# Pairwise bilinear embedding interactions and dense features through a small perceptron

A Trainium2 kernel in raw Bass, and a series of changes to it. Each change is traced through the code, then its result is given.

The batch of 1024 runs as eight tiles of 128 rows, and each tile as the 32 blocks of `PLAN`, 16 straight and 16 turned. GpSimd gathers 32 embedding fields per tile into one of two `emb` buffers; PE transposes them through `u_ps` slots and VectorE copies them into `emb_t`. For each block PE multiplies `emb_t` with `k_sb` into one of three two-bank `u_ps` slots, and VectorE multiplies the slot by the partner fields into the `prod_s` or `prod_t` ring. Straight products are summed by ScalarE and VectorE, turned ones by PE with `pick_sb`, and the perceptron of one tile runs among the blocks of the next, that of the last tile after its own blocks. `slot_filled` and `slot_emptied` count slot uses in the order of `slot_uses()`, and further semaphores order the rings, the gathers and the perceptron steps.

## The inputs

The reference program's inputs, by name, type and shape:

~~~text
dense_ctx: float32 [1024, 16]
ids: int32 [1024, 32]
tbl_0: float32 [12500, 64]
tbl_1: float32 [125000, 64]
tbl_2: float32 [1000, 64]
tbl_3: float32 [12500, 64]
tbl_4: float32 [12500, 64]
tbl_5: float32 [125000, 64]
tbl_6: float32 [12500, 64]
tbl_7: float32 [125000, 64]
tbl_8: float32 [1000, 64]
tbl_9: float32 [1000, 64]
tbl_10: float32 [1000, 64]
tbl_11: float32 [1000, 64]
tbl_12: float32 [1250, 64]
tbl_13: float32 [1000, 64]
tbl_14: float32 [1250, 64]
tbl_15: float32 [12500, 64]
tbl_16: float32 [1250, 64]
tbl_17: float32 [1000, 64]
tbl_18: float32 [12500, 64]
tbl_19: float32 [1250, 64]
tbl_20: float32 [12500, 64]
tbl_21: float32 [12500, 64]
tbl_22: float32 [1250, 64]
tbl_23: float32 [1000, 64]
tbl_24: float32 [1250, 64]
tbl_25: float32 [1250, 64]
tbl_26: float32 [1000, 64]
tbl_27: float32 [1000, 64]
tbl_28: float32 [1000, 64]
tbl_29: float32 [1000, 64]
tbl_30: float32 [1000, 64]
tbl_31: float32 [1000, 64]
W_top1: float32 [512, 512]
b_top1: float32 [512]
W_top2: float32 [512, 256]
b_top2: float32 [256]
W_top3: float32 [256, 1]
L0_rec_kernel: float32 [64, 496, 64]
~~~

## The kernel

This version passes the check below.

~~~python
from contextlib import ExitStack
from dataclasses import dataclass
import numpy as np
import concourse.bass as bass
from concourse import mybir
F32 = mybir.dt.float32
I32 = mybir.dt.int32
ALU = mybir.AluOpType
ACT = mybir.ActivationFunctionType
AX_X = mybir.AxisListType.X
P = 128
FIELDS = 32
EMBED = 64
BATCH = 1024
DENSE = 16
HID1, HID2 = 512, 256
TILES = BATCH // P
PAIRS = FIELDS * (FIELDS - 1) // 2
HALVES = 2
SLOTS = 8
BANK = SLOTS * EMBED
GROUPS = 4
GROUP = FIELDS // GROUPS
GROUP_PAIRS = GROUP // 2
@dataclass(frozen=True)
class Work:
    lower: tuple
    upper: tuple
    products: tuple
    slots: int = SLOTS
    def pieces(self):
        both = [(0, *p) for p in self.lower], [(1, *p) for p in self.upper]
        return [p for k in range(2) for side in both for p in side[k:k + 1]]
def full(m, c):
    return Work(((m, 0, SLOTS),), ((m, 0, SLOTS),), ((0, SLOTS, SLOTS * c, SLOTS * c),))
def own_first(g):
    m, f = GROUP_PAIRS * g, GROUP * g
    return Work(((m + 1, 0, 3), (m + 2, 3, 4)), ((m + 1, 0, 2), (m + 2, 2, 5)),
                ((0, 2, f, f), (2, 1, f + 3, f + 4), (3, 4, f, f)), 7)
def own_last(g):
    m, f = GROUP_PAIRS * g, GROUP * g
    return Work(((m, 0, 1), (m + 3, 1, 6)), ((m + 3, 0, 7),), ((0, 1, f + 1, f + 6), (1, 6, f, f)), 7)
def plan_blocks():
    def fulls(m):
        return [full(m, c) for c in range(m // GROUP_PAIRS)]
    blocks = [
        own_first(0), own_last(0), *fulls(4), *fulls(5), *fulls(6), own_first(1), *fulls(7), own_last(1),
        *fulls(8), *fulls(9), *fulls(10), own_first(2), *fulls(11), own_last(2),
        *fulls(12), *fulls(13), *fulls(14), own_first(3), *fulls(15)[:2], own_last(3), *fulls(15)[2:]]
    order = "SSSTTSSSTSSTTTST" "TSTSSSTTTSTSTTST"
    plan = list(zip(blocks, [kind == "T" for kind in order], strict=True))
    assert all(len(b.products) == 1 for b, turned in plan if turned)
    return plan
PLAN = plan_blocks()
BLOCKS = [b for b, _ in PLAN]
TURNED = [t for _, t in PLAN]
NB = len(BLOCKS)
NT = sum(TURNED)
NS = NB - NT
K_AT = [EMBED * sum(b.slots for b in BLOCKS[:n]) for n in range(NB + 1)]
T_INDEX = [sum(TURNED[:n]) for n in range(NB)]
S_INDEX = [n - T_INDEX[n] for n in range(NB)]
TURNED_AT = [n for n in range(NB) if TURNED[n]]
FIRST_PARTS = [(0, 4), (4, 6), (6, 8), (8, 10), (10, 12), (12, 14), (14, 16)]
SECOND_PARTS = [(0, 4), (4, 8), (8, 12), (12, 16)]
PARTS = [(0, 8), (8, 12), (12, 16)]
def parts_of(t):
    return (FIRST_PARTS, SECOND_PARTS)[t] if t < 2 else PARTS
def part_of(parts, n):
    return next(p for p, (_, stop) in enumerate(parts) if max(piece[0] for piece in BLOCKS[n].lower) < stop)
LOW = SLOTS // 2
ON_DVE = 4
USLOTS = 3
SRING = 5
TRING = 13
EMBS = 2
GATHER_AT = [
    ("u", 9), ("u", 10), ("u", 12), ("mlp", 2), ("u", 13), ("u", 14), ("u", 15), ("u", 17), ("u", 18), ("mlp", 3),
    ("u", 19), ("u", 21), ("u", 22), ("pick", 0), ("pick", 3), ("u", 24), ("u", 26), ("pick", 4), ("pick", 7),
    ("u", 28), ("u", 29), ("u", 31), ("pick", 10)]
OWN_GATHER_AT = [
    ("u", 0), ("u", 1), ("u", 3), ("pick", 15), ("u", 4), ("u", 5), ("u", 6), ("u", 8), ("mlp", 0)]
FIRST_GATHERS = {10: ("turn", 0), 12: ("u", 0), 14: ("u", 1), 16: ("turn", 1), 18: ("u", 2), 20: ("u", 3),
                 21: ("turn", 2), 22: ("u", 4), 23: ("u", 5), 24: ("u", 6), 25: ("turn", 3), 26: ("u", 7),
                 27: ("u", 8), 28: ("u", 9), 29: ("turn", 4), 30: ("u", 10), 31: ("u", 11)}
SECOND_GATHERS = [
    ("u", 12), ("u", 13), ("u", 14), ("u", 15), ("turn", 5), ("u", 16), ("u", 17), ("u", 18), ("u", 19), ("u", 20),
    ("turn", 6), ("u", 21), ("u", 22), ("u", 24), ("u", 25), ("pick", 1), ("u", 26), ("u", 27), ("pick", 5),
    ("u", 28), ("u", 29), ("u", 30), ("u", 31)]
assert len(GATHER_AT) + len(OWN_GATHER_AT) == FIELDS and len(SECOND_GATHERS) == len(GATHER_AT)
def gather_step(t, f):
    early = f < len(GATHER_AT)
    tile, step = (t - 1, GATHER_AT[f]) if early else (t, OWN_GATHER_AT[f - len(GATHER_AT)])
    return tile, step
def places(n):
    b = BLOCKS[n]
    found = []
    for half, side in enumerate((b.lower, b.upper)):
        with_k = {at + d: 2 * m + half for m, at, w in side for d in range(w)}
        other = {p[0] + d: p[2 + half] + d for p in b.products for d in range(p[1])}
        found += [(half * SLOTS + s, with_k[s], other[s]) for s in range(b.slots)]
    return found
def act_slots(n):
    return [s for s, _, _ in places(n)][:HALVES * BLOCKS[n].slots - ON_DVE]
ACT_COLUMN = [sum(len(act_slots(k)) for k in range(n) if not TURNED[k]) for n in range(NB)]
ON_ACT = sum(len(act_slots(n)) for n in range(NB) if not TURNED[n])
STRAIGHT = ON_ACT + NS * ON_DVE
S_CHUNKS = (STRAIGHT + DENSE) // P
T_CHUNKS = NT * HALVES * SLOTS // P
CHUNKS = S_CHUNKS + T_CHUNKS
QUAD = 32
PICK = T_CHUNKS * P
assert (STRAIGHT + DENSE) % P == 0 and (NT * HALVES * SLOTS) % P == 0 and CHUNKS == 4
def sum_place(b, half, d):
    return d % T_CHUNKS, QUAD * (half * HALVES + d // T_CHUNKS), b
def pair_row(i, j):
    i, j = min(i, j), max(i, j)
    return i * (2 * FIELDS - i - 1) // 2 + j - i - 1
def w1_rows():
    rows = [None] * (T_CHUNKS * P)
    for n in range(NB):
        if TURNED[n]:
            for s, j, i in places(n):
                chunk, quad, place = sum_place(T_INDEX[n], s // SLOTS, s % SLOTS // 2)
                rows[chunk * P + quad + 2 * place + s % 2] = pair_row(i, j)
    straight = [n for n in range(NB) if not TURNED[n]]
    rows += [pair_row(i, j) for n in straight for s, i, j in places(n) if s in act_slots(n)]
    rows += [pair_row(i, j) for n in straight for s, i, j in places(n) if s not in act_slots(n)]
    return rows + list(range(PAIRS, PAIRS + DENSE))
K_PER_LOAD = 2
K_WITH_PART = [4, 6, 8, 10, 12, 14, 16]
FIRST_TURN_AT = {0: 0, 2: 1, 4: 2, 7: 3, 10: 4, 16: 5, 21: 6}
EARLY_TURN_AT = 27
FIRST_EARLY_TURN_AT = 28
SECOND_TURN_AT = {0: 1, 5: 2, 12: 3}
TURN_AT = {3: 1, 12: 2}
def own_turns(t):
    return SECOND_TURN_AT if t == 1 else TURN_AT
def early_turn(t, n):
    return t + 1 < TILES and n == (EARLY_TURN_AT if t else FIRST_EARLY_TURN_AT)
def slot_uses():
    uses = []
    for t in range(TILES):
        for n in range(NB):
            if t == 0 and n in FIRST_TURN_AT:
                uses.append(("turn", 0, FIRST_TURN_AT[n]))
            uses.append(("u", t, n))
            if t > 0 and n in own_turns(t):
                uses.append(("turn", t, own_turns(t)[n]))
            if early_turn(t, n):
                uses.append(("turn", t + 1, 0))
    return uses
SLOT_USE = {use: at for at, use in enumerate(slot_uses())}
def used(t, n):
    return SLOT_USE["u", t, n] + 1
def turned(t, n):
    return SLOT_USE["turn", t, part_of(parts_of(t), n)] + 1
assert all(turned(t, n) < used(t, n) for t in range(TILES) for n in range(NB))
PORTION = NT // 4
LATE_SPREAD_AT, HIDDEN1_AT, LATE_HIDDEN1_AT, HIDDEN2_AT, SUMS_AT, LATE_SUMS_AT, SPREAD_AT = 3, 8, 12, 18, 23, 27, 31
LAST_SPREAD_AT = 29
PICKS_AT = [SUMS_AT, LATE_SUMS_AT, SPREAD_AT, LATE_SPREAD_AT]
MLP_STEPS_AT = [HIDDEN1_AT, HIDDEN1_AT, LATE_HIDDEN1_AT, HIDDEN2_AT]
STEPS = 3
LOGIT = CHUNKS - 1
def build(nc, ids, tables, k_pairs, dense, w1, b1, w2, b2, w3, ident, pick, out):
    with ExitStack() as ctx:
        def sb(name, shape, dt=F32):
            return ctx.enter_context(nc.sbuf_tensor(name, shape, dt))
        def sem(name):
            return ctx.enter_context(nc.semaphore(name))
        k_sb = sb("k_sb", [P, K_AT[NB]])
        emb = [sb(f"emb{u}", [P, FIELDS * EMBED]) for u in range(EMBS)]
        emb_t = [sb(f"emb_t{u}", [P, FIELDS // 2, P]) for u in range(2)]
        prod_s = [sb(f"prod_s{s}", [P, HALVES * BANK]) for s in range(SRING)]
        prod_t = [sb(f"prod_t{s}", [P, HALVES * BANK]) for s in range(TRING)]
        h0 = [sb(f"h0_{t}", [P, STRAIGHT + DENSE]) for t in range(TILES)]
        h0_t = sb("h0_t", [P, CHUNKS, P])
        h1_t = sb("h1_t", [P, 4, P])
        h2_t = sb("h2_t", [P, 2, P])
        y_row = sb("y_row", [1, BATCH])
        w1_sb = sb("w1_sb", [P, 4, HID1])
        w2_sb = sb("w2_sb", [P, 4, HID2])
        w3_sb = sb("w3_sb", [P, 2])
        b1_sb = sb("b1_sb", [P, 4])
        b2_sb = sb("b2_sb", [P, 2])
        id_sb = sb("id_sb", [P, P])
        pick_sb = sb("pick_sb", [P, 62])
        ids_sb = sb("ids_sb", [P, TILES, FIELDS], I32)
        u_ps = [ctx.enter_context(nc.psum_tensor(f"u_ps{s}", [P, HALVES * BANK], F32)) for s in range(USLOTS)]
        side_ps = ctx.enter_context(nc.psum_tensor("side_ps", [P, 4, P], F32))
        acc_ps = ctx.enter_context(nc.psum_tensor("acc_ps", [P, 2, 2 * P], F32))
        first_ids_loaded = sem("first_ids_loaded")
        ids_loaded = sem("ids_loaded")
        id_loaded = sem("id_loaded")
        pick_loaded = sem("pick_loaded")
        weights_loaded = sem("weights_loaded")
        dense_loaded = sem("dense_loaded")
        first_gathered = [sem(f"first_gathered{p}") for p in range(len(FIRST_PARTS))]
        second_gathered = [sem(f"second_gathered{p}") for p in range(len(SECOND_PARTS))]
        gathered = [[sem(f"gathered{b}_{p}") for p in range(len(PARTS))] for b in range(EMBS)]
        k_loaded = [sem(f"k_loaded{c}") for c in range(K_WITH_PART[-1])]
        slot_filled = sem("slot_filled")
        slot_emptied = sem("slot_emptied")
        summed_v = sem("summed_v")
        summed_a = sem("summed_a")
        acc_copied = sem("acc_copied")
        picked = sem("picked")
        mlp_mm = sem("mlp_mm")
        mlp_step = sem("mlp_step")
        logit_mm = sem("logit_mm")
        side_copied = sem("side_copied")
        last_turned = sem("last_turned")
        last_copied = sem("last_copied")
        last_h1_mm = sem("last_h1_mm")
        last_h1_a = sem("last_h1_a")
        last_h1_v = sem("last_h1_v")
        last_h2_mm = sem("last_h2_mm")
        last_h2_a = sem("last_h2_a")
        last_h2_v = sem("last_h2_v")
        y_copied = sem("y_copied")
        stored = sem("stored")
        last = TILES - 1
        h1_ps = [u_ps[SLOT_USE["u", last, n] % USLOTS][:, half * BANK:half * BANK + P]
                 for n in (NB - 3, NB - 2) for half in range(2)]
        h2_ps = [u_ps[SLOT_USE["u", last, NB - 1] % USLOTS][:, half * BANK:half * BANK + P] for half in range(2)]
        spread_ps = acc_ps[:, (last + 1) % 2].rearrange("p (c b) -> p c b", c=S_CHUNKS)
        block = ctx.enter_context(nc.Block())
        @block.gpsimd
        def _(pool):
            pool.wait_ge(first_ids_loaded, 16)
            for t in range(TILES):
                if t == 1:
                    pool.wait_ge(ids_loaded, 16)
                for f in range(FIELDS):
                    part = next(p for p, (_, stop) in enumerate(parts_of(t)) if f < 2 * stop)
                    arrived = (first_gathered, second_gathered)[t][part] if t < 2 else gathered[t % EMBS][part]
                    if t == 0 and f in FIRST_GATHERS or t == 1 and f < len(SECOND_GATHERS):
                        kind, at = SECOND_GATHERS[f] if t else FIRST_GATHERS[f]
                        if kind == "pick":
                            pool.wait_ge(picked, at + 1)
                        else:
                            pool.wait_ge(slot_emptied, SLOT_USE[kind, 0, at] + 1)
                    elif t > 0:
                        tile, (kind, at) = gather_step(t, f)
                        if kind == "u":
                            pool.wait_ge(slot_filled, used(tile, at))
                        elif kind == "pick":
                            of = tile - 1 if at >= 3 * PORTION else tile
                            pool.wait_ge(picked, of * NT + at + 1)
                        else:
                            pool.wait_ge(mlp_step, (tile - 1) * len(MLP_STEPS_AT) + at + 1)
                    nc.gpsimd.indirect_dma_start(
                        emb[t % EMBS][:, f * EMBED:(f + 1) * EMBED], None, tables[f],
                        bass.IndirectOffsetOnAxis(ap=ids_sb[:, t, f:f + 1], axis=0),
                    ).then_inc(arrived, 16)
        @block.sync
        def _(sp):
            by_tile = ids.rearrange("(t p) f -> p t f", p=P)
            sp.dma_start(ids_sb[:, 0], by_tile[:, 0]).then_inc(first_ids_loaded, 16)
            sp.dma_start(id_sb[:], ident).then_inc(id_loaded, 16)
            sp.dma_start(ids_sb[:, 1:], by_tile[:, 1:]).then_inc(ids_loaded, 16)
            c = 0
            for p, stop in enumerate(K_WITH_PART):
                while c < stop:
                    if c == 1 or (c > 1 and c == K_WITH_PART[p - 1]):
                        first, last = FIRST_PARTS[p]
                        sp.wait_ge(first_gathered[p], 16 * 2 * (last - first))
                    cols = slice(K_AT[c * K_PER_LOAD], K_AT[min((c + 1) * K_PER_LOAD, NB)])
                    sp.dma_start(k_sb[:, cols], k_pairs[:, cols]).then_inc(k_loaded[c], 16)
                    c += 1
            sp.dma_start(pick_sb[:], pick).then_inc(pick_loaded, 16)
            for t in range(TILES):
                sp.dma_start(h0[t][:, STRAIGHT:], dense[bass.ts(t, P), :]).then_inc(dense_loaded, 16)
            sp.dma_start(w1_sb[:], w1.rearrange("(c p) n -> p c n", p=P)).then_inc(weights_loaded, 16)
            sp.dma_start(w2_sb[:], w2.rearrange("(c p) n -> p c n", p=P)).then_inc(weights_loaded, 16)
            sp.dma_start(w3_sb[:], w3).then_inc(weights_loaded, 16)
            sp.dma_start(b1_sb[:], b1).then_inc(weights_loaded, 16)
            sp.dma_start(b2_sb[:], b2).then_inc(weights_loaded, 16)
            for t in range(TILES):
                sp.wait_ge(y_copied, t + 1)
                sp.dma_start(out[:, bass.ts(t, P)], y_row[:, bass.ts(t, P)]).then_inc(stored, 16)
            sp.wait_ge(stored, 16 * TILES)
        @block.scalar
        def _(act):
            def sum_block(t, n):
                act.wait_ge(slot_emptied, used(t, n))
                product = prod_s[(t * NS + S_INDEX[n]) % SRING]
                for at, s in enumerate(act_slots(n)):
                    slot = product[:, s * EMBED:(s + 1) * EMBED]
                    column = ACT_COLUMN[n] + at
                    done = nc.scalar.activation(slot, slot, ACT.Copy, accum_out=acc_ps[:, t % 2, column:column + 1])
                done.then_inc(summed_a, 1)
            def copy_acc(t):
                act.wait_ge(summed_a, (t + 1) * NS)
                nc.scalar.activation(h0[t][:, :ON_ACT], acc_ps[:, t % 2, :ON_ACT], ACT.Copy).then_inc(acc_copied, 1)
            def copy_spread(t):
                act.wait_ge(mlp_mm, 3 * t + 1)
                nc.scalar.activation(h0_t[:], side_ps[:], ACT.Copy).then_inc(side_copied, 1)
            def hidden1(t):
                act.wait_ge(mlp_mm, 3 * t + 2)
                for m in range(4):
                    done = nc.scalar.activation(h1_t[:, m], side_ps[:, m], ACT.Relu, bias=b1_sb[:, m:m + 1])
                done.then_inc(side_copied, 1)
            def hidden2(t):
                act.wait_ge(mlp_mm, 3 * t + 3)
                for m in range(2):
                    done = nc.scalar.activation(h2_t[:, m], side_ps[:, m], ACT.Relu, bias=b2_sb[:, m:m + 1])
                done.then_inc(side_copied, 1)
            def copy_logit(t):
                act.wait_ge(logit_mm, t + 1)
                if t + 1 < TILES:
                    act.wait_ge(picked, (t + 1) * NT + PORTION)
                nc.scalar.activation(y_row[:, bass.ts(t, P)], side_ps[0:1, LOGIT], ACT.Copy).then_inc(y_copied, 1)
            for t in range(TILES):
                if t == 1:
                    act.wait_ge(weights_loaded, 80)
                for n in range(NB):
                    if t > 0 and n == SUMS_AT:
                        copy_logit(t - 1)
                    if not TURNED[n]:
                        sum_block(t, n)
                    if t > 0 and n == 0:
                        copy_acc(t - 1)
                    if t > 0 and n == LATE_SPREAD_AT:
                        copy_spread(t - 1)
                    if t > 0 and n == LATE_HIDDEN1_AT:
                        hidden1(t - 1)
                    if t > 0 and n == HIDDEN2_AT:
                        hidden2(t - 1)
            copy_acc(last)
            act.wait_ge(last_turned, 1)
            nc.scalar.activation(h0_t[:, T_CHUNKS:], spread_ps, ACT.Copy).then_inc(last_copied, 1)
            act.wait_ge(picked, TILES * NT)
            nc.scalar.activation(h0_t[:, :T_CHUNKS], side_ps[:, :T_CHUNKS], ACT.Copy).then_inc(last_copied, 1)
            for m in (0, 2):
                act.wait_ge(last_h1_mm, m + 1)
                nc.scalar.activation(h1_t[:, m], h1_ps[m], ACT.Relu, bias=b1_sb[:, m:m + 1]).then_inc(last_h1_a, 1)
            act.wait_ge(last_h2_mm, 1)
            nc.scalar.activation(h2_t[:, 0], h2_ps[0], ACT.Relu, bias=b2_sb[:, 0:1]).then_inc(last_h2_a, 1)
            copy_logit(last)
        @block.vector
        def _(dve):
            def copy_turned(t, part):
                at = SLOT_USE["turn", t, part]
                dve.wait_ge(slot_filled, at + 1)
                first, last = parts_of(t)[part]
                turned_half = u_ps[at % USLOTS][:].rearrange("p (h m b) -> p m h b", h=HALVES, b=P // 2)
                nc.vector.tensor_copy(emb_t[t % 2][:, first:last, :].rearrange("p m (h b) -> p m h b", h=HALVES),
                                      turned_half[:, :last - first]).then_inc(slot_emptied, 1)
            def multiply(t, n):
                at = SLOT_USE["u", t, n]
                dve.wait_ge(slot_filled, at + 1)
                u = u_ps[at % USLOTS][:].rearrange("p (h x) -> p h x", h=HALVES)
                if TURNED[n]:
                    at = t * NT + T_INDEX[n]
                    if at >= TRING:
                        dve.wait_ge(picked, at - TRING + 1)
                    (_, _, i0, _), = BLOCKS[n].products
                    low = emb_t[t % 2][:, i0 // 2:i0 // 2 + LOW, :].rearrange("p k b -> p (k b)")
                    done = nc.vector.tensor_tensor(
                        prod_t[at % TRING][:].rearrange("p (h x) -> p h x", h=HALVES), u,
                        low.unsqueeze(1).to_broadcast([P, HALVES, BANK]), ALU.mult)
                else:
                    at = t * NS + S_INDEX[n]
                    if at >= SRING:
                        dve.wait_ge(summed_a, at - SRING + 1)
                        dve.wait_ge(summed_v, at - SRING + 1)
                    product = prod_s[at % SRING][:].rearrange("p (h x) -> p h x", h=HALVES)
                    by_field = emb[t % EMBS][:].rearrange("p (f e) -> p f e", e=EMBED)
                    for s, w, lower, upper in BLOCKS[n].products:
                        cols = slice(s * EMBED, (s + w) * EMBED)
                        if lower == upper:
                            low = emb[t % EMBS][:, lower * EMBED:(lower + w) * EMBED]
                            low = low.unsqueeze(1).to_broadcast([P, HALVES, w * EMBED])
                        else:
                            low = by_field[:, lower:upper + 1:upper - lower]
                        done = nc.vector.tensor_tensor(product[:, :, cols], u[:, :, cols], low, ALU.mult)
                done.then_inc(slot_emptied, 1)
            def sum_block(t, n):
                dve.wait_ge(slot_emptied, used(t, n))
                product = prod_s[(t * NS + S_INDEX[n]) % SRING]
                stop = (SLOTS + BLOCKS[n].slots) * EMBED
                cols = slice(stop - ON_DVE * EMBED, stop)
                column = ON_ACT + S_INDEX[n] * ON_DVE
                nc.vector.tensor_reduce(h0[t][:, column:column + ON_DVE],
                                        product[:, cols].rearrange("p (n e) -> p n e", e=EMBED), AX_X, ALU.add,
                                        ).then_inc(summed_v, 1)
            for t in range(TILES):
                for n in range(NB):
                    if t == 0 and n in FIRST_TURN_AT:
                        copy_turned(0, FIRST_TURN_AT[n])
                    multiply(t, n)
                    if t > 0 and n in own_turns(t):
                        copy_turned(t, own_turns(t)[n])
                    if early_turn(t, n):
                        copy_turned(t + 1, 0)
                    if n > 0 and not TURNED[n - 1]:
                        sum_block(t, n - 1)
                if not TURNED[NB - 1]:
                    sum_block(t, NB - 1)
            dve.wait_ge(weights_loaded, 80)
            for m in (1, 3):
                dve.wait_ge(last_h1_mm, m + 1)
                nc.vector.tensor_scalar(h1_t[:, m], h1_ps[m], b1_sb[:, m:m + 1], 0.0, ALU.add, ALU.max,
                                        ).then_inc(last_h1_v, 1)
            dve.wait_ge(last_h2_mm, 2)
            nc.vector.tensor_scalar(h2_t[:, 1], h2_ps[1], b2_sb[:, 1:2], 0.0, ALU.add, ALU.max).then_inc(last_h2_v, 1)
        @block.tensor
        def _(pe):
            def slot_free(at):
                if at >= USLOTS:
                    pe.wait_ge(slot_emptied, at - USLOTS + 1)
                return u_ps[at % USLOTS]
            def turn_part(t, part):
                first, stop = parts_of(t)[part]
                if t < 2:
                    pe.wait_ge((first_gathered, second_gathered)[t][part], 16 * 2 * (stop - first))
                else:
                    pe.wait_ge(gathered[t % EMBS][part], 16 * 2 * (stop - first) * (t // EMBS))
                u = slot_free(SLOT_USE["turn", t, part])
                for m in range(first, stop):
                    for half in range(HALVES):
                        rows = slice(half * P // 2, (half + 1) * P // 2)
                        at = half * BANK + (m - first) * P // 2
                        done = nc.tensor.transpose(u[:, at:at + P // 2],
                                                   emb[t % EMBS][rows, 2 * m * EMBED:(2 * m + 2) * EMBED],
                                                   id_sb[rows, rows])
                done.then_inc(slot_filled, 1)
            def block_u(t, n):
                pe.wait_ge(slot_emptied, turned(t, n))
                u = slot_free(SLOT_USE["u", t, n])
                if t == 0:
                    pe.wait_ge(k_loaded[n // K_PER_LOAD], 16)
                if TURNED[n]:
                    (m, _, _), = BLOCKS[n].lower
                    for d in range(LOW):
                        for half in range(HALVES):
                            rows = slice(half * EMBED, (half + 1) * EMBED)
                            done = nc.tensor.matmul(
                                u[:, half * BANK + d * P:half * BANK + (d + 1) * P],
                                k_sb[rows, K_AT[n] + d * P:K_AT[n] + (d + 1) * P],
                                emb_t[t % 2][rows, m], start=True, stop=True)
                else:
                    for half, m, s, w in BLOCKS[n].pieces():
                        rows = slice(half * EMBED, (half + 1) * EMBED)
                        done = nc.tensor.matmul(
                            u[:, half * BANK + s * EMBED:half * BANK + (s + w) * EMBED], emb_t[t % 2][rows, m],
                            k_sb[rows, K_AT[n] + s * EMBED:K_AT[n] + (s + w) * EMBED], start=True, stop=True)
                done.then_inc(slot_filled, 1)
            def pick_sums(t, first, stop):
                for b in range(first, stop):
                    at = t * NT + b
                    pe.wait_ge(slot_emptied, used(t, TURNED_AT[b]))
                    for half in range(HALVES):
                        for d in range(0, LOW, T_CHUNKS):
                            _, quad, place = sum_place(b, half, d)
                            cols = slice(half * BANK + d * P, half * BANK + d * P + PICK)
                            done = nc.tensor.matmul(
                                side_ps[quad:quad + QUAD, :T_CHUNKS].rearrange("p c b -> p (c b)"),
                                pick_sb[:, 30 - 2 * place:62 - 2 * place], prod_t[at % TRING][:, cols],
                                start=(b == 0), stop=(b == NT - 1))
                    done.then_inc(picked, 1)
            def sums(t):
                if t > 0:
                    logit(t - 1)
                pick_sums(t, 0, PORTION)
            def late_sums(t):
                if t > 0:
                    pe.wait_ge(y_copied, t)
                pick_sums(t, PORTION, 2 * PORTION)
            def late_spread(t):
                pick_sums(t, 3 * PORTION, NT)
                spread_straight(t, side_ps[:, T_CHUNKS:]).then_inc(mlp_mm, 1)
            def spread_straight(t, to):
                pe.wait_ge(summed_v, (t + 1) * NS)
                pe.wait_ge(acc_copied, t + 1)
                for c in range(S_CHUNKS):
                    done = nc.tensor.transpose(to[:, c], h0[t][:, c * P:(c + 1) * P], id_sb[:])
                return done
            def hidden1(t, portion):
                if portion == 0:
                    pe.wait_ge(side_copied, STEPS * t + 1)
                for m in range(2 * portion, 2 * portion + 2):
                    for c in range(4):
                        done = nc.tensor.matmul(side_ps[:, m], w1_sb[:, c, m * P:(m + 1) * P], h0_t[:, c],
                                                start=(c == 0), stop=(c == 3))
                    if m == 3:
                        done.then_inc(mlp_mm, 1)
                    else:
                        done.then_inc(mlp_step, 1)
            def hidden2(t):
                pe.wait_ge(side_copied, STEPS * t + 2)
                for m in range(2):
                    for c in range(4):
                        done = nc.tensor.matmul(side_ps[:, m], w2_sb[:, c, m * P:(m + 1) * P], h1_t[:, c],
                                                start=(c == 0), stop=(c == 3))
                    if m == 1:
                        done.then_inc(mlp_mm, 1)
                    else:
                        done.then_inc(mlp_step, 1)
            def logit(t):
                pe.wait_ge(side_copied, STEPS * t + 3)
                logit_sums().then_inc(logit_mm, 1)
            def logit_sums():
                for c in range(2):
                    done = nc.tensor.matmul(side_ps[0:1, LOGIT], w3_sb[:, c:c + 1], h2_t[:, c],
                                            start=(c == 0), stop=(c == 1))
                return done
            def last_hidden1(c):
                pe.wait_ge(slot_emptied, used(last, NB - 2))
                for m in range(4):
                    done = nc.tensor.matmul(h1_ps[m], w1_sb[:, c, m * P:(m + 1) * P], h0_t[:, c],
                                            start=(c == T_CHUNKS), stop=(c == T_CHUNKS - 1))
                    if c == T_CHUNKS - 1:
                        done.then_inc(last_h1_mm, 1)
            def last_hidden2():
                pe.wait_ge(slot_emptied, used(last, NB - 1))
                for c in range(4):
                    if c % 2 == 0:
                        pe.wait_ge(last_h1_a, c // 2 + 1)
                    else:
                        pe.wait_ge(last_h1_v, c // 2 + 1)
                    for m in range(2):
                        done = nc.tensor.matmul(h2_ps[m], w2_sb[:, c, m * P:(m + 1) * P], h1_t[:, c],
                                                start=(c == 0), stop=(c == 3))
                        if c == 3:
                            done.then_inc(last_h2_mm, 1)
            pe.wait_ge(id_loaded, 16)
            for t in range(TILES):
                if t == 1:
                    pe.wait_ge(weights_loaded, 80)
                    pe.wait_ge(dense_loaded, 16 * TILES)
                for n in range(NB):
                    if t == 0 and n in FIRST_TURN_AT:
                        turn_part(0, FIRST_TURN_AT[n])
                    block_u(t, n)
                    if t > 0:
                        if n == LATE_SPREAD_AT:
                            late_spread(t - 1)
                        if n == HIDDEN1_AT:
                            hidden1(t - 1, 0)
                        if n == LATE_HIDDEN1_AT:
                            hidden1(t - 1, 1)
                        if n == HIDDEN2_AT:
                            hidden2(t - 1)
                        if n in own_turns(t):
                            turn_part(t, own_turns(t)[n])
                    if n == SUMS_AT:
                        if t == 0:
                            pe.wait_ge(pick_loaded, 16)
                        sums(t)
                    if n == LATE_SUMS_AT:
                        late_sums(t)
                    if early_turn(t, n):
                        turn_part(t + 1, 0)
                    if n == (SPREAD_AT if t + 1 < TILES else LAST_SPREAD_AT):
                        pick_sums(t, 2 * PORTION, 3 * PORTION)
            pick_sums(last, 3 * PORTION, NT - 1)
            spread_straight(last, spread_ps).then_inc(last_turned, 1)
            pick_sums(last, NT - 1, NT)
            pe.wait_ge(last_copied, 1)
            for c in range(T_CHUNKS, CHUNKS):
                last_hidden1(c)
            pe.wait_ge(last_copied, 2)
            for c in range(T_CHUNKS):
                last_hidden1(c)
            last_hidden2()
            pe.wait_ge(last_h2_a, 1)
            pe.wait_ge(last_h2_v, 1)
            logit_sums().then_inc(logit_mm, 1)
def by_partition(v):
    return np.ascontiguousarray(np.asarray(v).reshape(-1, P).T)
def k_by_block(k):
    blocks = np.empty((HALVES * EMBED, K_AT[NB]), k.dtype)
    for n in range(NB):
        for s, with_k, other in places(n):
            pair = k[:, pair_row(with_k, other)]
            half, at = s // SLOTS, K_AT[n] + s % SLOTS * EMBED
            blocks[half * EMBED:(half + 1) * EMBED, at:at + EMBED] = pair if with_k > other else pair.T
    return blocks
def kernel(**inputs):
    import concourse.bacc as bacc
    from concourse.bass_utils import run_bass_kernel_spmd
    pick = np.zeros((P, 62), np.float32)
    pick[:EMBED, 30] = 1
    pick[EMBED:, 31] = 1
    arrays = {
        "ids": np.asarray(inputs["ids"]),
        "k_pairs": np.ascontiguousarray(k_by_block(np.asarray(inputs["L0_rec_kernel"]))),
        "dense": np.asarray(inputs["dense_ctx"]),
        "w1": np.asarray(inputs["W_top1"])[w1_rows()],
        "b1": by_partition(inputs["b_top1"]),
        "w2": np.asarray(inputs["W_top2"]),
        "b2": by_partition(inputs["b_top2"]),
        "w3": by_partition(inputs["W_top3"]),
        "ident": np.eye(P, dtype=np.float32),
        "pick": pick,
    }
    for f in range(FIELDS):
        arrays[f"tbl_{f}"] = np.asarray(inputs[f"tbl_{f}"])
    nc = bacc.Bacc("TRN2", target_bir_lowering=False, num_devices=1)
    ap = {n: nc.dram_tensor(n, a.shape, mybir.dt.from_np(a.dtype), kind="ExternalInput").ap()
          for n, a in arrays.items()}
    out = nc.dram_tensor("out", (1, BATCH), F32, kind="ExternalOutput").ap()
    build(nc, ap["ids"], [ap[f"tbl_{f}"] for f in range(FIELDS)], ap["k_pairs"], ap["dense"],
          ap["w1"], ap["b1"], ap["w2"], ap["b2"], ap["w3"], ap["ident"], ap["pick"], out)
    r = run_bass_kernel_spmd(nc, [arrays], core_ids=[0])
    return r.results[0]["out"].reshape(BATCH, 1)
~~~

## The check

Each version is built for the chip and then run in the instruction-level simulator with its race detector on. The run must end, and the outputs must be finite and agree with the reference within bounds. A version can fail by a data race (a PSUM bank conflict among them), a semaphore race, a deadlock, NaN or inf, wrong values, a read of memory that it has not written, or a refusal by the build. The simulator fills memory that was never written with NaN and refuses most reads of bytes that still belong to an earlier tile.

## Change 1, to the kernel above

~~~diff
--- before.py
+++ after.py
@@ -107,6 +107,9 @@
 STRAIGHT = ON_ACT + NS * ON_DVE
 S_CHUNKS = (STRAIGHT + DENSE) // P
 T_CHUNKS = NT * HALVES * SLOTS // P
+LAST_STRAIGHT = max(n for n in range(NB) if not TURNED[n])
+LAST_ON_ACT = BLOCKS[LAST_STRAIGHT].slots
+LAST_SHARED = ACT_COLUMN[LAST_STRAIGHT] + LAST_ON_ACT
 CHUNKS = S_CHUNKS + T_CHUNKS
 QUAD = 32
 PICK = T_CHUNKS * P
@@ -286,14 +289,16 @@
             def sum_block(t, n):
                 act.wait_ge(slot_emptied, used(t, n))
                 product = prod_s[(t * NS + S_INDEX[n]) % SRING]
-                for at, s in enumerate(act_slots(n)):
+                here = act_slots(n)[:LAST_ON_ACT] if (t, n) == (last, LAST_STRAIGHT) else act_slots(n)
+                for at, s in enumerate(here):
                     slot = product[:, s * EMBED:(s + 1) * EMBED]
                     column = ACT_COLUMN[n] + at
                     done = nc.scalar.activation(slot, slot, ACT.Copy, accum_out=acc_ps[:, t % 2, column:column + 1])
                 done.then_inc(summed_a, 1)
             def copy_acc(t):
                 act.wait_ge(summed_a, (t + 1) * NS)
-                nc.scalar.activation(h0[t][:, :ON_ACT], acc_ps[:, t % 2, :ON_ACT], ACT.Copy).then_inc(acc_copied, 1)
+                stop = ON_ACT if t < last else LAST_SHARED
+                nc.scalar.activation(h0[t][:, :stop], acc_ps[:, t % 2, :stop], ACT.Copy).then_inc(acc_copied, 1)
             def copy_spread(t):
                 act.wait_ge(mlp_mm, 3 * t + 1)
                 nc.scalar.activation(h0_t[:], side_ps[:], ACT.Copy).then_inc(side_copied, 1)
@@ -329,10 +334,10 @@
                     if t > 0 and n == HIDDEN2_AT:
                         hidden2(t - 1)
             copy_acc(last)
+            act.wait_ge(picked, TILES * NT)
+            nc.scalar.activation(h0_t[:, :T_CHUNKS], side_ps[:, :T_CHUNKS], ACT.Copy).then_inc(last_copied, 1)
             act.wait_ge(last_turned, 1)
             nc.scalar.activation(h0_t[:, T_CHUNKS:], spread_ps, ACT.Copy).then_inc(last_copied, 1)
-            act.wait_ge(picked, TILES * NT)
-            nc.scalar.activation(h0_t[:, :T_CHUNKS], side_ps[:, :T_CHUNKS], ACT.Copy).then_inc(last_copied, 1)
             for m in (0, 2):
                 act.wait_ge(last_h1_mm, m + 1)
                 nc.scalar.activation(h1_t[:, m], h1_ps[m], ACT.Relu, bias=b1_sb[:, m:m + 1]).then_inc(last_h1_a, 1)
@@ -380,6 +385,10 @@
             def sum_block(t, n):
                 dve.wait_ge(slot_emptied, used(t, n))
                 product = prod_s[(t * NS + S_INDEX[n]) % SRING]
+                if (t, n) == (last, LAST_STRAIGHT):
+                    upper = product[:, BANK:BANK + (ON_ACT - LAST_SHARED) * EMBED]
+                    nc.vector.tensor_reduce(h0[t][:, LAST_SHARED:ON_ACT],
+                                            upper.rearrange("p (n e) -> p n e", e=EMBED), AX_X, ALU.add)
                 stop = (SLOTS + BLOCKS[n].slots) * EMBED
                 cols = slice(stop - ON_DVE * EMBED, stop)
                 column = ON_ACT + S_INDEX[n] * ON_DVE
@@ -507,13 +516,11 @@
                     done = nc.tensor.matmul(side_ps[0:1, LOGIT], w3_sb[:, c:c + 1], h2_t[:, c],
                                             start=(c == 0), stop=(c == 1))
                 return done
-            def last_hidden1(c):
-                pe.wait_ge(slot_emptied, used(last, NB - 2))
-                for m in range(4):
+            def last_hidden1(m, first, stop):
+                for c in range(first, stop):
                     done = nc.tensor.matmul(h1_ps[m], w1_sb[:, c, m * P:(m + 1) * P], h0_t[:, c],
-                                            start=(c == T_CHUNKS), stop=(c == T_CHUNKS - 1))
-                    if c == T_CHUNKS - 1:
-                        done.then_inc(last_h1_mm, 1)
+                                            start=(c == 0), stop=(c == CHUNKS - 1))
+                return done
             def last_hidden2():
                 pe.wait_ge(slot_emptied, used(last, NB - 1))
                 for c in range(4):
@@ -557,14 +564,15 @@
                     if n == (SPREAD_AT if t + 1 < TILES else LAST_SPREAD_AT):
                         pick_sums(t, 2 * PORTION, 3 * PORTION)
             pick_sums(last, 3 * PORTION, NT - 1)
+            pick_sums(last, NT - 1, NT)
             spread_straight(last, spread_ps).then_inc(last_turned, 1)
-            pick_sums(last, NT - 1, NT)
+            pe.wait_ge(slot_emptied, used(last, NB - 2))
             pe.wait_ge(last_copied, 1)
-            for c in range(T_CHUNKS, CHUNKS):
-                last_hidden1(c)
+            for m in range(4):
+                last_hidden1(m, 0, T_CHUNKS)
             pe.wait_ge(last_copied, 2)
-            for c in range(T_CHUNKS):
-                last_hidden1(c)
+            for m in range(4):
+                last_hidden1(m, T_CHUNKS, CHUNKS).then_inc(last_h1_mm, 1)
             last_hidden2()
             pe.wait_ge(last_h2_a, 1)
             pe.wait_ge(last_h2_v, 1)
~~~

For the last straight block of the last tile, three of ScalarE's sums move to VectorE, and the closing picks, spread, copies and first-layer matmuls are reordered. Two things are to be checked: whether `h0[last]` columns `LAST_SHARED:ON_ACT` receive exactly the sums of `act_slots` that ScalarE drops, before `spread_straight` reads them, and whether each `last_copied` count covers the `h0_t` chunks that `last_hidden1` then reads.

Block 30 is the last straight one, with 7 slots, so `LAST_ON_ACT` is 7 and `LAST_SHARED` is 166 + 7 = 173, against `ON_ACT` 176. `act_slots(30)` lists slots 0–6 and 8–10; ScalarE keeps 0–6. VectorE reduces elements 512:704, slots 8–10, into columns 173:176, and `copy_acc(last)` stops at 173. ScalarE's in-place writes touch no slot that VectorE reads. The added reduction precedes the one raising `summed_v` on a queue that the Trainium skill (PSUM — Partial Sum Buffer) calls strict FIFO, and `spread_straight` waits for `summed_v` 128 and `acc_copied` 8. The columns are complete when read.

ScalarE's first closing copy waits for `picked` 128 and fills `h0_t` chunks 0–1; the second waits for `last_turned` and fills 2–3. PE issues picks and spread first, then reads chunks 0–1 after `last_copied` 1 and chunks 2–3 after 2. The four `h1_ps` sums stay open between the loops, each in its own 2 KiB bank, so one's `start=(c == 0)` clears no other.

Verdict: it passes the check.

Result: the version passed the check.

## Change 2, to the kernel above

~~~diff
--- before.py
+++ after.py
@@ -62,10 +62,7 @@
 S_INDEX = [n - T_INDEX[n] for n in range(NB)]
 TURNED_AT = [n for n in range(NB) if TURNED[n]]
 FIRST_PARTS = [(0, 4), (4, 6), (6, 8), (8, 10), (10, 12), (12, 14), (14, 16)]
-SECOND_PARTS = [(0, 4), (4, 8), (8, 12), (12, 16)]
 PARTS = [(0, 8), (8, 12), (12, 16)]
-def parts_of(t):
-    return (FIRST_PARTS, SECOND_PARTS)[t] if t < 2 else PARTS
 def part_of(parts, n):
     return next(p for p, (_, stop) in enumerate(parts) if max(piece[0] for piece in BLOCKS[n].lower) < stop)
 LOW = SLOTS // 2
@@ -80,13 +77,14 @@
     ("u", 28), ("u", 29), ("u", 31), ("pick", 10)]
 OWN_GATHER_AT = [
     ("u", 0), ("u", 1), ("u", 3), ("pick", 15), ("u", 4), ("u", 5), ("u", 6), ("u", 8), ("mlp", 0)]
-FIRST_GATHERS = {10: ("turn", 0), 12: ("u", 0), 14: ("u", 1), 16: ("turn", 1), 18: ("u", 2), 20: ("u", 3),
-                 21: ("turn", 2), 22: ("u", 4), 23: ("u", 5), 24: ("u", 6), 25: ("turn", 3), 26: ("u", 7),
-                 27: ("u", 8), 28: ("u", 9), 29: ("turn", 4), 30: ("u", 10), 31: ("u", 11)}
+FIRST_GATHERS = {10: ("turn", 0), 12: ("u", 0), 14: ("u", 1), 16: ("turn", 1), 17: ("u", 2), 18: ("u", 3),
+                 19: ("turn", 2), 20: ("u", 4), 21: ("u", 5), 22: ("u", 6), 23: ("u", 7), 24: ("turn", 3),
+                 25: ("u", 8), 26: ("u", 9), 27: ("u", 10), 28: ("u", 11), 29: ("turn", 4), 30: ("u", 12),
+                 31: ("u", 13)}
 SECOND_GATHERS = [
-    ("u", 12), ("u", 13), ("u", 14), ("u", 15), ("turn", 5), ("u", 16), ("u", 17), ("u", 18), ("u", 19), ("u", 20),
-    ("turn", 6), ("u", 21), ("u", 22), ("u", 24), ("u", 25), ("pick", 1), ("u", 26), ("u", 27), ("pick", 5),
-    ("u", 28), ("u", 29), ("u", 30), ("u", 31)]
+    ("u", 14), ("u", 15), ("u", 16), ("turn", 5), ("u", 18), ("u", 19), ("u", 20), ("u", 21), ("u", 22), ("turn", 6),
+    ("u", 23), ("pick", 1), ("u", 24), ("u", 25), ("u", 26), ("u", 27), ("pick", 5), ("u", 28), ("u", 29), ("u", 30),
+    ("u", 31), ("pick", 9), ("pick", 11)]
 assert len(GATHER_AT) + len(OWN_GATHER_AT) == FIELDS and len(SECOND_GATHERS) == len(GATHER_AT)
 def gather_step(t, f):
     early = f < len(GATHER_AT)
@@ -145,8 +143,8 @@
             if t == 0 and n in FIRST_TURN_AT:
                 uses.append(("turn", 0, FIRST_TURN_AT[n]))
             uses.append(("u", t, n))
-            if t > 0 and n in own_turns(t):
-                uses.append(("turn", t, own_turns(t)[n]))
+            if t > 0 and n in TURN_AT:
+                uses.append(("turn", t, TURN_AT[n]))
             if early_turn(t, n):
                 uses.append(("turn", t + 1, 0))
     return uses
@@ -154,7 +152,7 @@
 def used(t, n):
     return SLOT_USE["u", t, n] + 1
 def turned(t, n):
-    return SLOT_USE["turn", t, part_of(parts_of(t), n)] + 1
+    return SLOT_USE["turn", t, part_of(PARTS if t else FIRST_PARTS, n)] + 1
 assert all(turned(t, n) < used(t, n) for t in range(TILES) for n in range(NB))
 PORTION = NT // 4
 LATE_SPREAD_AT, HIDDEN1_AT, LATE_HIDDEN1_AT, HIDDEN2_AT, SUMS_AT, LATE_SUMS_AT, SPREAD_AT = 3, 8, 12, 18, 23, 27, 31
@@ -197,7 +195,6 @@
         weights_loaded = sem("weights_loaded")
         dense_loaded = sem("dense_loaded")
         first_gathered = [sem(f"first_gathered{p}") for p in range(len(FIRST_PARTS))]
-        second_gathered = [sem(f"second_gathered{p}") for p in range(len(SECOND_PARTS))]
         gathered = [[sem(f"gathered{b}_{p}") for p in range(len(PARTS))] for b in range(EMBS)]
         k_loaded = [sem(f"k_loaded{c}") for c in range(K_WITH_PART[-1])]
         slot_filled = sem("slot_filled")
@@ -233,8 +230,9 @@
                 if t == 1:
                     pool.wait_ge(ids_loaded, 16)
                 for f in range(FIELDS):
-                    part = next(p for p, (_, stop) in enumerate(parts_of(t)) if f < 2 * stop)
-                    arrived = (first_gathered, second_gathered)[t][part] if t < 2 else gathered[t % EMBS][part]
+                    parts = PARTS if t else FIRST_PARTS
+                    part = next(p for p, (_, stop) in enumerate(parts) if f < 2 * stop)
+                    arrived = gathered[t % EMBS][part] if t else first_gathered[part]
                     if t == 0 and f in FIRST_GATHERS or t == 1 and f < len(SECOND_GATHERS):
                         kind, at = SECOND_GATHERS[f] if t else FIRST_GATHERS[f]
                         if kind == "pick":
@@ -344,7 +342,7 @@
             def copy_turned(t, part):
                 at = SLOT_USE["turn", t, part]
                 dve.wait_ge(slot_filled, at + 1)
-                first, last = parts_of(t)[part]
+                first, last = FIRST_PARTS[part] if t == 0 else PARTS[part]
                 turned_half = u_ps[at % USLOTS][:].rearrange("p (h m b) -> p m h b", h=HALVES, b=P // 2)
                 nc.vector.tensor_copy(emb_t[t % 2][:, first:last, :].rearrange("p m (h b) -> p m h b", h=HALVES),
                                       turned_half[:, :last - first]).then_inc(slot_emptied, 1)
@@ -391,8 +389,8 @@
                     if t == 0 and n in FIRST_TURN_AT:
                         copy_turned(0, FIRST_TURN_AT[n])
                     multiply(t, n)
-                    if t > 0 and n in own_turns(t):
-                        copy_turned(t, own_turns(t)[n])
+                    if t > 0 and n in TURN_AT:
+                        copy_turned(t, TURN_AT[n])
                     if early_turn(t, n):
                         copy_turned(t + 1, 0)
                     if n > 0 and not TURNED[n - 1]:
@@ -413,11 +411,13 @@
                     pe.wait_ge(slot_emptied, at - USLOTS + 1)
                 return u_ps[at % USLOTS]
             def turn_part(t, part):
-                first, stop = parts_of(t)[part]
-                if t < 2:
-                    pe.wait_ge((first_gathered, second_gathered)[t][part], 16 * 2 * (stop - first))
+                if t == 0:
+                    first, stop = FIRST_PARTS[part]
+                    pe.wait_ge(first_gathered[part], 16 * 2 * (stop - first))
                 else:
-                    pe.wait_ge(gathered[t % EMBS][part], 16 * 2 * (stop - first) * (t // EMBS))
+                    first, stop = PARTS[part]
+                    fills = t // EMBS if t % EMBS == 0 else t // EMBS + 1
+                    pe.wait_ge(gathered[t % EMBS][part], 16 * 2 * (stop - first) * fills)
                 u = slot_free(SLOT_USE["turn", t, part])
                 for m in range(first, stop):
                     for half in range(HALVES):
@@ -544,8 +544,8 @@
                             hidden1(t - 1, 1)
                         if n == HIDDEN2_AT:
                             hidden2(t - 1)
-                        if n in own_turns(t):
-                            turn_part(t, own_turns(t)[n])
+                        if n in TURN_AT:
+                            turn_part(t, TURN_AT[n])
                     if n == SUMS_AT:
                         if t == 0:
                             pe.wait_ge(pick_loaded, 16)
~~~

The second tile drops its own part list, turn schedule and semaphores for those of later tiles, and the gather pacing of the first two tiles is rewritten. Two things are to be checked: whether every wait in `FIRST_GATHERS` and `SECOND_GATHERS` can be met without a field gathered later, and whether `fills` in `turn_part` matches the increments of `gathered` for odd and even tiles.

In tile 0, turns 0 to 4 need fields up to 7, 11, 15, 19 and 23. `FIRST_GATHERS` waits for turns 0, 1 and 2 before fields 10, 16 and 19. `("u", 7)` lies behind turn 3 and gates field 23; `("u", 10)` lies behind turn 4 and gates field 27; `("u", 13)` at field 31 comes ahead of turn 5. The `k_sb` loads for these blocks wait for parts already turned by then.

In `SECOND_GATHERS` all of tile 0 has been issued. The one step needing tile 1 is the early turn after block 28, part (0, 8), fields 0–15. `("u", 28)` at field 17 precedes it; blocks 29–31 and picks 9 and 11 follow it and gate fields 18–22. Each wait can be met.

From tile 1 on every gather adds 16 to `gathered[t % EMBS][part]`, so one tile adds 16 × 2 × (stop - first) per part. Tile 0 uses `first_gathered`, so tiles 2, 4, 6 are fills 1, 2, 3, which is `t // EMBS`; tiles 1, 3, 5, 7 are fills 1 to 4, which is `t // EMBS + 1`. The counts agree.

Verdict: it passes the check.

Result: the version passed the check.

## Change 3, on top of change 2

~~~diff
--- before.py
+++ after.py
@@ -77,14 +77,13 @@
     ("u", 28), ("u", 29), ("u", 31), ("pick", 10)]
 OWN_GATHER_AT = [
     ("u", 0), ("u", 1), ("u", 3), ("pick", 15), ("u", 4), ("u", 5), ("u", 6), ("u", 8), ("mlp", 0)]
-FIRST_GATHERS = {10: ("turn", 0), 12: ("u", 0), 14: ("u", 1), 16: ("turn", 1), 17: ("u", 2), 18: ("u", 3),
-                 19: ("turn", 2), 20: ("u", 4), 21: ("u", 5), 22: ("u", 6), 23: ("u", 7), 24: ("turn", 3),
-                 25: ("u", 8), 26: ("u", 9), 27: ("u", 10), 28: ("u", 11), 29: ("turn", 4), 30: ("u", 12),
-                 31: ("u", 13)}
+FIRST_GATHERS = {10: ("turn", 0), 12: ("u", 0), 14: ("u", 1), 16: ("turn", 1), 18: ("u", 2), 20: ("u", 3),
+                 21: ("turn", 2), 22: ("u", 4), 23: ("u", 5), 24: ("u", 6), 25: ("turn", 3), 26: ("u", 7),
+                 27: ("u", 8), 28: ("u", 9), 29: ("turn", 4), 30: ("u", 10), 31: ("u", 11)}
 SECOND_GATHERS = [
-    ("u", 14), ("u", 15), ("u", 16), ("turn", 5), ("u", 18), ("u", 19), ("u", 20), ("u", 21), ("u", 22), ("turn", 6),
-    ("u", 23), ("pick", 1), ("u", 24), ("u", 25), ("u", 26), ("u", 27), ("pick", 5), ("u", 28), ("u", 29), ("u", 30),
-    ("u", 31), ("pick", 9), ("pick", 11)]
+    ("u", 12), ("u", 13), ("u", 14), ("u", 15), ("turn", 5), ("u", 16), ("u", 17), ("u", 18), ("u", 19), ("u", 20),
+    ("turn", 6), ("u", 21), ("u", 22), ("u", 24), ("u", 25), ("pick", 1), ("u", 26), ("u", 27), ("pick", 5),
+    ("u", 28), ("u", 29), ("u", 30), ("u", 31)]
 assert len(GATHER_AT) + len(OWN_GATHER_AT) == FIELDS and len(SECOND_GATHERS) == len(GATHER_AT)
 def gather_step(t, f):
     early = f < len(GATHER_AT)
@@ -127,13 +126,10 @@
     return rows + list(range(PAIRS, PAIRS + DENSE))
 K_PER_LOAD = 2
 K_WITH_PART = [4, 6, 8, 10, 12, 14, 16]
-FIRST_TURN_AT = {0: 0, 2: 1, 4: 2, 7: 3, 10: 4, 16: 5, 21: 6}
+FIRST_TURN_AT = {0: 0, 2: 1, 4: 2, 8: 3, 12: 4, 18: 5, 23: 6}
 EARLY_TURN_AT = 27
-FIRST_EARLY_TURN_AT = 28
-SECOND_TURN_AT = {0: 1, 5: 2, 12: 3}
+FIRST_EARLY_TURN_AT = 30
 TURN_AT = {3: 1, 12: 2}
-def own_turns(t):
-    return SECOND_TURN_AT if t == 1 else TURN_AT
 def early_turn(t, n):
     return t + 1 < TILES and n == (EARLY_TURN_AT if t else FIRST_EARLY_TURN_AT)
 def slot_uses():
~~~

The first tile's later turns and its early turn of the next tile move to later blocks, earlier gather pacing lists return, and `own_turns` is deleted. Two things are to be checked: whether each `turn` wait in `FIRST_GATHERS` and `SECOND_GATHERS` can be met from fields already gathered, and whether each part in `FIRST_TURN_AT` is turned before the first block that reads it from `emb_t`.

`slot_uses` now places tile 0's turns 3 to 6 before blocks 8, 12, 18 and 23, and the next tile's early turn after block 30. Turns 0 to 4 need fields up to 7, 11, 15, 19 and 23. `FIRST_GATHERS` waits for them before fields 10, 16, 21, 25 and 29, so the fields needed are already issued. Turns 5 and 6 are awaited at fields 4 and 10 of tile 1, after all 32 fields of tile 0. The early turn needs fields 0–15 of tile 1, and the only wait behind it, `("u", 31)`, gates field 22. No wait depends on a later field.

`FIRST_PARTS` begin at pairs 0, 4, 6, 8, 10, 12 and 14. The first blocks with a pair of each part in `lower` are 0, 2, 4, 8, 12, 18 and 24; the turns stand before blocks 0, 2, 4, 8, 12, 18 and 23. `block_u` waits for `slot_emptied` at `turned(t, n)`, which `copy_turned` raises on writing `emb_t`. A turned block's `low` takes pairs of earlier groups. `own_turns` has no caller, since `slot_uses` and both loops read `TURN_AT`.

Verdict: it passes the check.

Result: the version passed the check.

## Change 4, to the kernel above

~~~diff
--- before.py
+++ after.py
@@ -60,6 +60,7 @@
 K_AT = [EMBED * sum(b.slots for b in BLOCKS[:n]) for n in range(NB + 1)]
 T_INDEX = [sum(TURNED[:n]) for n in range(NB)]
 S_INDEX = [n - T_INDEX[n] for n in range(NB)]
+STRAIGHT_AT = [n for n in range(NB) if not TURNED[n]]
 TURNED_AT = [n for n in range(NB) if TURNED[n]]
 FIRST_PARTS = [(0, 4), (4, 6), (6, 8), (8, 10), (10, 12), (12, 14), (14, 16)]
 SECOND_PARTS = [(0, 4), (4, 8), (8, 12), (12, 16)]
@@ -71,7 +72,9 @@
 LOW = SLOTS // 2
 ON_DVE = 4
 USLOTS = 3
-SRING = 5
+SRING = 8
+H0S = 3
+YS = 2
 TRING = 13
 EMBS = 2
 GATHER_AT = [
~~~

The ring of straight product buffers grows from five to eight, and the names `STRAIGHT_AT`, `H0S` and `YS` are added without being used. Two things are to be checked: whether all SBUF tensors, with eight `prod_s` buffers, fit in the usable bytes of a partition, and whether the `summed_a` and `summed_v` waits in `multiply` still protect each `prod_s` buffer before reuse.

Every `sb` call enters its tensor on the one `ctx`, so all are live together. Per partition, `k_sb` takes 64 × 248 floats, 63,488 bytes; `emb` and `emb_t` 16,384 each; `prod_t` 13 × 4,096 = 53,248; `h0` 8,192. Eight `prod_s` take 32,768 where five took 20,480. `h0_t`, `h1_t`, `h2_t` and `y_row` add 9,216, `w1_sb` and `w2_sb` 12,288, and the five small tensors from `w3_sb` to `pick_sb` 792. That makes 212,760 bytes ahead of the last call, `ids_sb`, which asks for 8 × 32 × 4 = 1,024.

The Trainium skill (SBUF — State Buffer) gives 224 KiB less 16 KiB of descriptor scratch, 212,992 bytes. No more than 232 remain, so `ids_sb` has no place and the allocation stops there.

In `multiply`, straight use `at` waits for `summed_a` and `summed_v` at `at - SRING + 1`, which is at - 7, and the buffer's former use is at - 8, whose sum brings exactly that count. Those waits scale with `SRING` and hold; the build ends at the allocation.

Verdict: the build refuses it.

Result: the version was refused by the build.

~~~text
AssertionError: ran out of SBUF while allocating tensor ids_sb (dt.int32[128, 8, 32]); need 1024B, have 8B (base=229336, top=229344)
  line 609, in kernel: build(nc, ap["ids"], [ap[f"tbl_{f}"] for f in range(FIELDS)], ap["k_pairs"], ap["dense"],
  line 192, in build: ids_sb = sb("ids_sb", [P, TILES, FIELDS], I32)
  line 172, in sb: return ctx.enter_context(nc.sbuf_tensor(name, shape, dt))
~~~

## Change 5, on top of change 1

~~~diff
--- before.py
+++ after.py
@@ -289,8 +289,7 @@
             def sum_block(t, n):
                 act.wait_ge(slot_emptied, used(t, n))
                 product = prod_s[(t * NS + S_INDEX[n]) % SRING]
-                here = act_slots(n)[:LAST_ON_ACT] if (t, n) == (last, LAST_STRAIGHT) else act_slots(n)
-                for at, s in enumerate(here):
+                for at, s in enumerate(act_slots(n)):
                     slot = product[:, s * EMBED:(s + 1) * EMBED]
                     column = ACT_COLUMN[n] + at
                     done = nc.scalar.activation(slot, slot, ACT.Copy, accum_out=acc_ps[:, t % 2, column:column + 1])
~~~

ScalarE again sums every slot of `act_slots` for the last straight block, while VectorE's extra reduction and the shortened `copy_acc` stay. Two things are to be checked: whether ScalarE's in-place writes to `prod_s` are ordered against VectorE's read of `upper`, and whether `h0[last]` columns `LAST_SHARED:ON_ACT` hold correct sums when `spread_straight` reads them.

`act_slots(30)` holds slots 0–6 and 8–10, and ScalarE's loop again covers all ten for the last tile. `nc.scalar.activation(slot, slot, ACT.Copy, ...)` writes each slot in place, so slots 8–10 rewrite elements 512:704 of the product buffer. VectorE's `upper` is `product[:, BANK:BANK + (ON_ACT - LAST_SHARED) * EMBED]`, from 512 over 3 × 64 elements: the same bytes.

ScalarE's `sum_block` waits only for `slot_emptied` at `used(t, n)`, and VectorE's waits for that same count. The `multiply` of block 30 releases both. `summed_a` and `summed_v` are raised after the sums, and neither `sum_block` waits for them. ScalarE can write slot 8 while VectorE is still reading it, with no line ordering the two: a race on that `prod_s` buffer.

Columns 173:176 of `h0[last]` have one writer, VectorE's reduction, since `copy_acc` stops at 173, and `spread_straight` waits for `summed_v` 128. `ACT.Copy` writes each product back over the bytes it was read from, so the values are meant to stay the same; the broken rule is the unordered write.

Verdict: it fails with a data race.

Result: the version failed with a data race.

~~~text
RaceCondition: Single-core race (core 0)
WRITE(prod_s2) without proper synchronization with prior op READ(prod_s2) which is DVE instruction #509, but this WRITE is only synchronized with DVE instructions through #507.
Prior Instruction I-4064 : DVE TensorReduce wait:S[slot_emptied]>=284 out=[dt.float32@h0_7_set+173:[[256, 128], [1, 3]]] in=[dt.float32@prod_s2_set+512:[[1024, 128], [64, 3], [1, 64]]] op=AluOpType.add axis=AxisListType.X 
Current Instruction I-2763 : ACT Activation out=[dt.float32@prod_s2_set+512:[[1024, 128], [1, 64]], dt.float32@acc_ps_set+429:[[512, 128], [1, 1]]] in=[dt.float32@prod_s2_set+512:[[1024, 128], [1, 64]], 0, 1, 0] func=ActivationFunctionType.Copy 
~~~
